# A change to a kernel

A Trainium2 kernel in raw Bass. Each change is traced through the code before it is run; then its result is given, and at the end why.

## The inputs

From the reference program:

~~~python
kernel_name = 'mk_gnn_resnorm_d1_gnn_r8_15c3ff'
~~~

The reference program's inputs, by name, type and shape:

~~~text
x: float32 [1250, 768]
src: int32 [41250]
dst: int32 [41250]
edge_weight1: float32 [41250, 1]
L0_gnn_W_ah: float32 [768, 768]
L0_gnn_b_ah: float32 [768]
L0_gnn_W0: float32 [768, 768]
L0_gnn_a_src0: float32 [4, 192]
L0_gnn_a_dst0: float32 [4, 192]
L0_gnn_b0: float32 [768]
L0_gnn_W1: float32 [768, 768]
L0_gnn_a_src1: float32 [4, 192]
L0_gnn_a_dst1: float32 [4, 192]
L0_gnn_b1: float32 [768]
L0_gnn_W2: float32 [768, 768]
L0_gnn_a_src2: float32 [4, 192]
L0_gnn_a_dst2: float32 [4, 192]
L0_gnn_b2: float32 [768]
L0_gnn_W_out: float32 [2304, 768]
L0_gnn_b_out: float32 [768]
~~~

## The kernel

This version passes the check below. Parts that the changes do not touch are left out, as marked.

~~~python
from contextlib import ExitStack
import concourse.bass as bass
from concourse import mybir
N, D = 1250, 768
LAYERS, HEADS = 3, 4
C = D // HEADS
EDGES = 41250
SLOPE = 0.2
EPS = 1e-05
PT = 125
NT = N // PT
KP = 128
KT = D // KP
LH = LAYERS * HEADS
WD = 25
NW = N // WD
MC = NT * WD
CPW = 8
EPR = 2
SLOT = KP * CPW
EPAD = 2 * EDGES + 2 * SLOT
GE = 33
GP = EDGES // (PT * GE)
PASSES = -(-EDGES // SLOT)
BLOCKS = CPW // EPR * 3
# ... lines 26 to 38 stand in the diff
DEFER = LH - 2
TAKEN = 2 * NT // (PAIRS - 2)
LATE_AT = (5, 14, 16, 18, 20)
PARTS = 2 * LAYERS
SCORES_AT = 15
W0_AT = 15
ROUND_AT = 4
# ... lines 46 to 50 left out
PK = 2 * C // KP
OK = LAYERS * KT
PSLOTS = 5
XSLOTS = 2
VSLOTS = 3
NOBODY = -3.0e38
ROWS16 = (slice(0, 112), slice(112, PT))
HUGE = 1.0e30
MORE_STEPS = 7
# ... lines 60 to 76 stand in the diff
    ds = bass.ds
    h_dram = nc.dram_tensor("h_dram", (N, LH, C), f32).ap()
    as_dram = nc.dram_tensor("as_dram", (LH, N), f32).ap()
    u_dram = nc.dram_tensor("u_dram", (2 * LH, N), f32).ap()
    xs_dram = nc.dram_tensor("xs_dram", (NT, KP, OK, PT), f32).ap()
    with ExitStack() as ctx:
        def sb(name, shape, dt=f32):
            return ctx.enter_context(nc.sbuf_tensor(name, shape, dt))
        def sem(name):
            return ctx.enter_context(nc.semaphore(name))
# ... lines 87 to 90 left out
        R_CNT = region("R_CNT", 6256)
        R_W = region("R_W", 11440)
        R_X1 = region("R_X1", 7504)
        R_XIN = region("R_XIN", 7680)
        R_MASK = region("R_MASK", 6256)
        R_HOUT = region("R_HOUT", 2 * D)
        R_ROWS = region("R_ROWS", OK * D - 6256 - 2 * D)
        R_EXP = region("R_EXP", 5000)
        assert at["R_W"] == at["R_CNT"] + 4 * 6256
        assert at["R_ROWS"] == at["R_MASK"] + 4 * (6256 + 2 * D)
        def rounded(name, region, start, shape):
            return nc.alloc_sbuf_tensor_at(name, [128, *shape], f32r, offset=at[region] + 4 * start)
        def view(region, start, rows, shape, dt=f32):
            size = 1
            for s in shape:
                size *= s
            words = size * (2 if dt in (f16, bf16, u16) else 4) // 4
            v = region[0:rows, start:start + words]
            if dt != f32:
                v = v.bitcast(dt)
            names = "abcd"[:len(shape)]
            if len(shape) > 1:
                v = v.rearrange(f"p ({' '.join(names)}) -> p {' '.join(names)}",
                                **dict(zip(names[1:], shape[1:])))
# ... lines 115 to 152 stand in the diff
        w_at = [(0, 7504)] + [(4808, 2504), (0, 7504)] * 2 + [(4808, 2504)]
        Wl_hi = [rounded("Wl_hi0", "R_EXP", 0, (KT, HALF))]
        Wl_hi += [rounded(f"Wl_hi{n}", "R_W", w_at[n][0], (KT, HALF)) for n in range(1, PARTS)]
        Wl_lo = [rounded(f"Wl_lo{n}", "R_W", w_at[n][1], (KT, HALF)) for n in range(PARTS)]
        w_raw = [view(R_W, w_at[n][1], KP, (KT, HALF))[0] for n in range(PARTS)]
        asB, o = view(R_ROWS, 0, KP, (2, N))
        masked, o = view(R_ROWS, o, PT, (2, N), bf16)
        z, o = view(R_ROWS, o, PT, (2, NT, LH))
        uT, _ = view(R_ROWS, o, 2 * LH, (N,))
        prob = [view(R_W, N * i, PT, (N,))[0] for i in range(PSLOTS)]
        hB, _ = view(R_W, 7576, PT, (2, NT, HW))
        uB0, o = view(R_EXP, 0, KP, (2, N))
        expo, _ = view(R_EXP, o, PT, (XSLOTS, N))
        uB1, o = view(R_X1, 0, KP, (2, N))
        uB = [uB0, uB1]
        masked2, o = view(R_X1, o, PT, (TAKEN, N), bf16)
        uT2, o = view(R_X1, o, 2 * LH, (N,))
        z2, o = view(R_X1, o, PT, (2, NT, LH))
        amax_late, _ = view(R_X1, o, PT, (NT,))
        att, o = view(R_XIN, 0, PT, (NT, 2 * C))
        xsT, _ = view(R_XIN, o, KP, (PK, N))
        Wo_sb = nc.alloc_sbuf_tensor_at("Wo_sb", [128, OK, D], f32, offset=at["R_MASK"])[:]
        Wo_hi = rounded("Wo_hi", "R_CNT", 0, (OK, D))
        Wo_lo = rounded("Wo_lo", "R_MASK", 0, (OK, D))
        xs_first, _ = view(R_EXP, 0, KP, (OK, PT))
        xs_raw = [view(R_W, 7576, KP, (OK, PT))[0], view(R_X1, 0, KP, (OK, PT))[0]]
        xs_hi = [rounded("xs_hi0", "R_XIN", 0, (OK, PT)), rounded("xs_hi1", "R_X1", 2504, (OK, PT))]
        xs_lo = [rounded("xs_lo0", "R_XIN", 2256, (OK, PT)), rounded("xs_lo1", "R_X1", 4760, (OK, PT))]
        early = OK - PK
        xres, _ = view(R_W, 9832, PT, (2, D))
        yt, o = view(R_EXP, 2504, PT, (2, D))
        boB, _ = view(R_EXP, o, PT, (D,))
        yo, _ = view(R_XIN, 4512, PT, (2, D))
        h_outs, _ = view(R_HOUT, 0, 128, (2, D))
        h_out = h_outs[0:PT]
        ident = sb("ident", [128, 128])
# ... lines 189 to 191 left out
        V = u_place[:, 0:KT * 2 * LH].rearrange("p (k h) -> p k h", k=KT)
# ... lines 193 to 196 left out
        b_ah_sb = sb("b_ah_sb", [KP, KT])
# ... lines 198 to 201 left out
        ab = sb("ab", [NW, 3])
        longest = sb("longest", [1, 4], i32)
        table = sb("table", [1, NW + 2], i32)
        block_no = sb("block_no", [1, NW], i32)
# ... lines 206 to 209 left out
        ps = ctx.enter_context(nc.psum_tensor("ps", [128, 8 * BANK], f32))
        bank = lambda b: ps[:, b * BANK:(b + 1) * BANK]
        def out_at(q, t):
            return t * 256 + (3 * BANK if q == 1 and t >= 4 else 0)
        OWN_FIRST = list(range(4, NT)) + list(range(4))
        names = """edges_in small_in consts_made edges_f reach_sb reachT_ps ab_sb rows_ps table_sb
            turn_ps turn_sb ones_ready win_done acc_free stage_sb mask_mm mask_ready
            more_in more_chain more_read more_ones more_ps more_stage more_mm more_mask
            v_made x1_lo asad_ps asadT_ps asadT_sb as_stored
            max_made scores_ready b_pair_sb uT_ps uT_sb u_stored
            late_moved w_in w_hi w_lo h_ps h_sb x_ready exp_done p_ready p_used hB_ones
# ... lines 221 to 226 stand in the diff
        asB_in = [sem("asB_in0"), sem("asB_in1")]
        h_stored = [sem("h_stored0"), sem("h_stored1")]
        uB_in = [sem("uB_in0"), sem("uB_in1")]
        hB_in = [sem("hB_in0"), sem("hB_in1")]
        xs_in = [sem("xs_in0"), sem("xs_in1")]
        res_in = [sem("res_in0"), sem("res_in1")]
        a_in = [sem(f"a_in{l}") for l in range(LAYERS)]
        wv_in = [sem(f"wv_in{i}") for i in range(VSLOTS)]
        out_stored = [sem("out_stored0"), sem("out_stored1")]
# ... lines 236 to 241 left out
            return eng.value_load(block_no[0:1, ds(w, 1)], min_val=0, max_val=NT - 1)
        def w_half(n):
            return W_all[n // 2].rearrange("(k p) f -> p k f", p=KP)[:, :, n % 2 * HALF:(n % 2 + 1) * HALF]
        def acc_cols(w):
            return ps[0:PT, w // 2 % 2 * BANK + w % 2 * MC:w // 2 % 2 * BANK + w % 2 * MC + MC]
        @block.sync
        def _(sp):
# ... lines 249 to 277 stand in the diff
            sp.wait_ge(S["turn_ps"], x1_whole(KT - 1))
            sp.dma_start(w_raw[1], w_half(1)).then_inc(S["w_in"], 16)
            more, each = passes(sp)
            with sp.Fori(0, more) as t:
                with sp.Fori(0, each) as w:
                    sp.wait_ge(S["more_read"], t * NW + w + 1)
                    start = sp.value_load(table[0:1, ds(w, 1)], min_val=0, max_val=EDGES)
                    sp.dma_start(e8[:, 0], edges[:, ds(start + t * SLOT + SLOT, SLOT)].rearrange("s (p i) -> p s i", i=CPW)
                                 ).then_inc(S["more_in"], 16)
            def load_as(hh):
                if hh >= 2:
                    sp.wait_ge(S["max_made"], NT * (hh - 1))
                sp.dma_start(asB[:, hh % 2], as_dram[hh:hh + 1].broadcast_to((KP, N))).then_inc(asB_in[hh % 2], 16)
            sp.wait_ge(S["asadT_sb"], len(GROUPS))
# ... lines 292 to 297 left out
            sp.wait_ge(S["uT_sb"], len(GROUPS))
# ... lines 299 to 301 left out
            def load_u(p, q):
                sp.dma_start(uB[q], uu[ds(2 * p + q, 1)].broadcast_to((KP, 2, N))).then_inc(uB_in[q], 16)
            def load_h(p, q):
                for rows in ROWS16:
                    sp.dma_start(hB[rows, q, :, 0:C].rearrange("n t (o c) -> n t o c", o=1),
                                 h_dram.rearrange("(t n) h c -> n t h c", n=PT)[rows, :, ds(2 * p + q, 1)]
# ... lines 308 to 316 left out
            sp.wait_ge(h_stored[0], 32 * (LAYERS * NT // 2 + 1))
            sp.wait_ge(h_stored[1], 32 * (LAYERS * NT // 2 + 1))
# ... lines 319 to 327 left out
            sp.wait_ge(S["uT_sb"], 2 * len(GROUPS))
            for w in range(2):
                rows = slice(w * LH + DEFER, (w + 1) * LH)
                sp.dma_start(u_dram[rows], uT2[rows]).then_inc(S["u_stored"], 16)
# ... lines 332 to 347 left out
            def store(t):
                sp.wait_ge(S["yo_ready"], t + 1)
                for rows in ROWS16:
                    sp.dma_start(out[t * PT + rows.start:t * PT + rows.stop], yo[rows, t % 2]).then_inc(out_stored[t % 2], 16)
# ... lines 352 to 354 left out
            sp.dma_start(boB, b_out.broadcast_to((PT, D))).then_inc(S["bo_in"], 16)
# ... lines 356 to 367 left out
        def _(pool):
            n = [0]
            def link(ins):
                n[0] += 1
                ins.then_inc(S["pchain"], 1)
                pool.wait_ge(S["pchain"], n[0])
            link(nc.gpsimd.memset(ident[:], 0.0))
            link(nc.gpsimd.affine_select(out=ident[:], in_=ident[:], compare_op=ALU.not_equal, fill=1.0,
                                         base=0, pattern=[[-1, 128]], channel_multiplier=1))
            link(nc.gpsimd.iota(win_hi, pattern=[[WD, NW]], base=WD - 1, channel_multiplier=0,
                                allow_small_or_imprecise_dtypes=True))
            link(nc.gpsimd.iota(win_lo, pattern=[[WD, NW]], base=0, channel_multiplier=0,
                                allow_small_or_imprecise_dtypes=True))
            link(nc.gpsimd.iota(to_end, pattern=[[-GE, GP]], base=EDGES, channel_multiplier=-GP * GE,
                                allow_small_or_imprecise_dtypes=True))
            nc.gpsimd.iota(group_end, pattern=[[GE, GP]], base=GE, channel_multiplier=GP * GE,
# ... lines 384 to 386 left out
            nc.gpsimd.iota(cols.rearrange("p (q c) -> p q c", c=EPR), pattern=[[1, PT], [0, EPR]], base=0,
                           channel_multiplier=0, allow_small_or_imprecise_dtypes=True).then_inc(S["consts_made"], 1)
            nc.gpsimd.tensor_copy(ident16[:], ident[:]).then_inc(S["consts_made"], 1)
# ... lines 390 to 392 left out
            nc.gpsimd.memset(hB[:, :, :, C:HW], 1.0).then_inc(S["hB_ones"], 1)
# ... lines 394 to 400 left out
            pool.sem_inc(S["xs_free"], 1)
            with pool.Fori(0, PAIRS - 2) as p:
                store_pair(p)
            pool.wait_ge(S["max_made"], LH * NT)
            pool.wait_ge(S["u_stored"], 16 * 3)
            pool.dma_start(Wo_sb, W_out.rearrange("(k p) f -> p k f", p=KP)).then_inc(S["wo_in"], 16)
            for p in range(PAIRS - 2, PAIRS):
# ... lines 408 to 430 stand in the diff
                nc.scalar.copy(cntT[:, :, 2 * WD * i:2 * WD * (i + 1)], acc).then_inc(S["acc_free"], 1)
                if 2 * WD * i >= RING:
                    act.wait_ge(S["mask_mm"], (2 * WD * (i + 1) - 1 - RING) // PT + 1)
                o = 2 * WD * i % RING
                nc.scalar.activation(stage[:, :, o:o + 2 * WD], acc, ACT.Relu, bias=1.0, scale=-1.0
                                     ).then_inc(S["stage_sb"], 1)
            def mask_out(out, first, signal):
                flat = out.rearrange("p o n -> p (o n)")
                nc.scalar.activation(flat[:, 0:8 * PT].rearrange("p (b n) -> p b n", b=2),
                                     ps[0:PT, first * BANK:(first + 2) * BANK].rearrange("p (b n) -> p b n", b=2)[:, :, 0:4 * PT],
# ... lines 441 to 463 stand in the diff
            for w in range(NW):
                if w % 2:
                    counts_out(w // 2)
                for i in range(x1_upto(w - 1) // KT, x1_upto(w) // KT):
                    x1_out(i)
                for b in range(NT - 1):
# ... lines 470 to 475 left out
            def round_w(n):
                act.wait_ge(S["w_in"], 16 * n + 16)
                nc.scalar.copy(Wl_hi[n][:], w_raw[n]).then_inc(S["w_hi"], 1)
# ... lines 479 to 483 left out
            act.wait_ge(S["v_made"], 2 * HEADS * KT * LAYERS)
            act.wait_ge(S["asad_ps"], KT)
            for g, (t0, w) in enumerate(GROUPS):
                nc.scalar.copy(asadT[:, t0 * PT:(t0 + w) * PT], bank(2 + g)[0:2 * LH, 0:w * PT]).then_inc(S["asadT_sb"], 1)
# ... lines 488 to 501 left out
            def shifts_out(first, place):
                for i, (g, w) in enumerate(GROUPS):
                    act.wait_ge(S["uT_ps"], first + i + 1)
                    nc.scalar.copy(place[:, g * PT:(g + w) * PT], bank(5 + i)[0:2 * LH, 0:w * PT]).then_inc(S["uT_sb"], 1)
            def h_part(n):
                l, c = n // 2, n % 2
                for t in range(NT):
# ... lines 509 to 512 left out
                    nc.scalar.copy(h_out[:, slot, t % 2 * HALF:(t % 2 + 1) * HALF],
                                   bank((2 * c + t) % 4)[0:PT, 0:HALF]).then_inc(S["h_sb"], 1)
                    if t % 2:
                        act.wait_ge(S["h_sb"], NT * n + t + 5)
                        for rows in ROWS16:
                            act.dma_start(h_dram.rearrange("(t p) (m h) c -> p t m (h c)", p=PT, h=2)
                                          [rows, t - 1:t + 1, n:n + 1],
                                          h_out[rows, slot].rearrange("p (t o f) -> p t o f", t=2, o=1)
# ... lines 521 to 531 left out
            def exp_tile(p, r):
# ... lines 533 to 537 left out
                nc.scalar.activation(prob[r % PSLOTS], expo[:, r % XSLOTS], ACT.Exp,
                                     bias=s02[:, r % NT, ds(2 * p + r // NT, 1)]).then_inc(S["exp_done"], 1)
# ... lines 540 to 543 left out
            def head_out(p, q):
# ... lines 545 to 547 left out
                for t in range(NT):
                    o = out_at(q, t)
                    nc.scalar.activation(att[:, t, q * C:(q + 1) * C], ps[0:PT, o:o + C], ACT.Copy,
                                         scale=rinv[:, q, t:t + 1]).then_inc(S["out_evac"], 1)
            def features(p, k):
                if k == 0:
                    act.wait_ge(S["xs_free"], p + 1)
                    nc.scalar.copy(b_pair[:], b_all_sb[:, ds(PK * p, PK)]).then_inc(S["b_pair_sb"], 1)
                    act.wait_ge(S["b_pair_sb"], p + 1)
                for i, (g, w) in enumerate(GROUPS):
                    act.wait_ge(S["attT_ps"], 9 * p + 3 * k + i + 2)
                    nc.scalar.activation(xsT[:, k, g * PT:(g + w) * PT], bank(5 + i)[:, 0:w * PT], ACT.Relu,
                                         bias=b_pair[:, k:k + 1]).then_inc(S["attT_sb"], 1)
            def pair(p, last, shifts_here=False):
                for r in range(NT, 2 * NT if last else 3 * NT):
                    exp_tile(p, r)
                    if shifts_here and r == NT:
                        shifts_out(len(GROUPS), uT2)
# ... lines 566 to 579 left out
            def round_wo(k):
                nc.scalar.copy(Wo_hi[:, k], Wo_sb[:, k]).then_inc(S["wo_hi"], 1)
# ... lines 582 to 589 left out
            nc.scalar.copy(xs_hi[1][:, 0:early], xs_raw[1][:, 0:early]).then_inc(S["xs_hi"], 1)
            act.wait_ge(S["attT_sb"], 9 * PAIRS + 1)
            nc.scalar.copy(xs_hi[1][:, early:OK], xsT[:, :, PT:2 * PT]).then_inc(S["late_hi"], 1)
            for k in range(HI_FIRST, OK):
                round_wo(k)
            for t in range(NT):
                if 2 <= t + 1 < NT:
# ... lines 597 to 600 left out
                    nc.scalar.copy(xs_hi[(t + 1) % 2][:], xs_raw[(t + 1) % 2]).then_inc(S["xs_hi"], 1)
                act.wait_ge(S["stat_done"], t + 1)
                nc.scalar.activation(rstd[:, t % 2, 0:1], mv[:, t % 2, 1:2], ACT.Sqrt, bias=epsc[:, 0:1]).then_inc(S["std_done"], 1)
        @block.vector
        def _(dve):
            n = [0]
            def link(ins):
                n[0] += 1
                ins.then_inc(S["chain"], 1)
# ... lines 610 to 612 left out
            link(nc.vector.tensor_copy(e_f, e_int))
            groups = e_f.rearrange("p (g e) -> p g e", e=GE)
            link(nc.vector.tensor_reduce(highest, groups, axis=AX.X, op=ALU.max))
            link(nc.vector.tensor_reduce(lowest, groups, axis=AX.X, op=ALU.min))
            dve.wait_ge(S["consts_made"], 1)
            over_w = lambda v: v.unsqueeze(1).broadcast_to((PT, NW, GP))
            over_g = lambda v: v.unsqueeze(2).broadcast_to((PT, NW, GP))
            nc.vector.tensor_tensor(reaches[:, 0], over_w(highest), over_g(win_lo), ALU.is_ge)
            link(nc.vector.tensor_tensor(reaches[:, 1], over_g(win_hi), over_w(lowest), ALU.is_ge))
            nc.vector.tensor_tensor(reaches[:, 0], reaches[:, 0], over_w(to_end), ALU.mult)
            link(nc.vector.tensor_tensor(reaches[:, 1], reaches[:, 1], over_w(group_end), ALU.mult))
            nc.vector.tensor_reduce(reach.rearrange("p s w -> p (s w)"), reaches.rearrange("p s w g -> p (s w) g"),
                                    axis=AX.X, op=ALU.max).then_inc(S["reach_sb"], 1)
            dve.wait_ge(S["reachT_ps"], 1)
            link(nc.vector.tensor_reduce(ab[:, 0:2], bank(2)[0:NW, 0:256].rearrange("p (w c) -> p w c", w=2)[:, :, 0:PT],
                                         axis=AX.X, op=ALU.max))
            nc.vector.tensor_tensor(ab[:, 2:3], ab[:, 0:1], ab[:, 1:2], ALU.add).then_inc(S["ab_sb"], 1)
            dve.wait_ge(S["rows_ps"], 1)
            nc.vector.tensor_scalar(table[0:1, 0:NW], bank(3)[0:1, 0:NW], -1.0, float(EDGES), ALU.mult, ALU.add
                                    ).then_inc(S["table_sb"], 1)
            def reduce_v(l, k):
                i = KT * l + k
                if k == 0:
                    dve.wait_ge(a_in[l], 16)
                dve.wait_ge(wv_in[i % VSLOTS], 16 * (i // VSLOTS + 1))
                for w in range(2):
                    for h in range(HEADS):
                        m = 2 * HEADS * i + HEADS * w + h
                        col = w * LH + l * HEADS + h
# ... lines 642 to 656 stand in the diff
                link(nc.vector.tensor_scalar(j.rearrange("p w h c -> p w (h c)"), s, 1.0 / PT, 0.5 / PT - 0.5, ALU.mult, ALU.add))
                link(nc.vector.tensor_scalar(j, j, MAGIC, -MAGIC, ALU.add, ALU.add))
                nc.vector.scalar_tensor_tensor(out=k3[:, :, :, 2], in0=j, scalar=-float(PT), in1=halves(s),
                                               op0=ALU.mult, op1=ALU.add)
                link(nc.vector.scalar_tensor_tensor(out=t, in0=halves(d), scalar=float(NT), in1=j, op0=ALU.mult, op1=ALU.add))
                at = first.unsqueeze(2).broadcast_to((KP, count, CPW)).rearrange("p w (h c) -> p w h c", c=EPR)
                link(nc.vector.tensor_tensor(k3[:, :, :, 0], t, at, ALU.subtract))
                link(nc.vector.tensor_scalar(k3[:, :, :, 1], k3[:, :, :, 0], -float(PT), None, ALU.add))
            def one_hots(key, slot):
                blocks = BLOCKS
                return nc.vector.tensor_tensor(
# ... lines 668 to 673 stand in the diff
                dve.wait_ge(win_in[i], 16 * (w1 - w0))
                key_columns(e8[:, w0:w1], keys[:, w0:w1], win_at[:, w0:w1], w1 - w0, key_room, link)
                for w in range(w0, w1):
                    if w >= ONES:
                        dve.wait_ge(S["win_done"], w - ONES + 1)
                    one_hots(keys[:, w], ones[:, w % ONES]).then_inc(S["ones_ready"], 1)
                if i == 0:
                    link(nc.vector.tensor_reduce(longest[0:1, 0:1], bank(3)[0:1, NW:2 * NW], axis=AX.X, op=ALU.max))
# ... lines 682 to 689 left out
            def more_counts():
# ... lines 691 to 694 left out
                with dve.Fori(0, more) as t:
                    with dve.Fori(0, each) as w:
                        nth = t * NW + w
                        done = [0]
                        def step(ins):
                            done[0] += 1
                            ins.then_inc(S["more_chain"], 1)
                            dve.wait_ge(S["more_chain"], nth * MORE_STEPS + done[0])
                        dve.wait_ge(S["more_in"], nth * 16 + 16)
                        key_columns(e8[:, 0:1], keys[:, 0:1], win_at[:, ds(w, 1)], 1, key_room_more, step)
# ... lines 705 to 708 left out
                        acc = bank(7)[0:PT, 256:256 + MC].rearrange("p (x j) -> p j x", j=NT)
                        step(nc.vector.tensor_tensor(part, acc, part, ALU.add))
                        dve.wait_ge(S["more_mm"], nth + 1)
                        nc.vector.tensor_scalar(stage_more, cntT[:, :, ds(block_of(dve, w) * PT, PT)], 0.0, None,
                                                ALU.is_equal).then_inc(S["more_stage"], 1)
            def rest_w(n):
                dve.wait_ge(S["w_hi"], n + 1)
# ... lines 716 to 722 stand in the diff
                dve.wait_ge(S["turn_sb"], x1_whole(m))
                dve.wait_ge(S["asad_ps"], m + 1)
                nc.vector.tensor_tensor(x1_lo[:, m], x1T[:, m], x1_hi[:, m].bitcast(f32), ALU.subtract
                                        ).then_inc(S["x1_lo"], 1)
            more_counts()
            rest_w(1)
            dve.wait_ge(S["asadT_ps"], 1)
            link(nc.vector.tensor_copy(asad[:], bank(7)[0:PT, 0:NT * 2 * LH].rearrange("p (t h) -> p t h", t=NT)))
# ... lines 731 to 734 left out
            for hh in range(DEFER):
                dve.wait_ge(asB_in[hh % 2], 16 * (hh // 2 + 1))
                for b in range(NT):
# ... lines 738 to 742 left out
                    nc.vector.tensor_tensor_reduce(out=masked[:, i % 2], in0=mask[:, b], in1=asB[0:PT, hh % 2], scale=1.0,
# ... lines 744 to 778 left out
            def invert(p, q):
                dve.wait_ge(S["p_used"], 2 * NT * p + NT * (q + 1) + PSLOTS)
                dve.wait_ge(S["out_evac"], NT * (2 * p + q + 1) + 1)
                for t0, t1 in ((0, 4), (4, NT)):
                    o = out_at(q, t0)
                    ins = nc.vector.tensor_scalar(rsum[:, q, t0:t1], ps[0:PT, o:o + (t1 - t0) * 256]
                                                  .rearrange("p (t w) -> p t w", w=256)[:, :, C], 1e-16, None, ALU.add)
                ins.then_inc(S["rsum_sb"], 1)
# ... lines 787 to 792 left out
            def late_max(pp, e, j):
                b = e * TAKEN + j
                nc.vector.tensor_tensor_reduce(out=masked2[:, j], in0=mask[:, b], in1=asB[0:PT, pp], scale=1.0,
# ... lines 796 to 851 left out
            for t in range(NT):
# ... lines 853 to 857 left out
                ins = nc.vector.tensor_tensor(yt[:, i].rearrange("p (c f) -> p c f", c=2), y_ps,
                                              boB.rearrange("p (c f) -> p c f", c=2), ALU.add)
                ins.then_inc(S["y_sum"], 1)
# ... lines 861 to 865 left out
                for c in range(2):
                    ins = nc.vector.bn_stats(stats[:, c], yt[:, i, c * HALF:(c + 1) * HALF])
                link(ins)
                nc.vector.bn_aggr(mv[:, i], stats[:].rearrange("p c s -> p (c s)")).then_inc(S["stat_done"], 1)
                dve.wait_ge(S["std_done"], t + 1)
                link(nc.vector.reciprocal(rstd[:, i, 1:2], rstd[:, i, 0:1]))
                if t >= 2:
                    dve.wait_ge(out_stored[i], 32 * (t // 2))
                nc.vector.tensor_scalar(yo[:, i], yt[:, i], mv[:, i, 0:1], rstd[:, i, 1:2], ALU.subtract,
                                        ALU.mult).then_inc(S["yo_ready"], 1)
        @block.tensor
# ... lines 877 to 889 stand in the diff
                    for c in range(EPR):
                        ins = mm(acc, o[:, h, 2, :, c], o[:, h, 0:2, :, c].rearrange("p g q -> p (g q)"),
                                 start=(first and h == 0 and c == 0), stop=(last and h == CPW // EPR - 1 and c == EPR - 1), skip_group_check=True)
                return ins
            def window(w):
                if w % 2 == 0 and w >= 4:
                    pe.wait_ge(S["acc_free"], w // 2 - 1)
                    pe.wait_ge(S["stage_sb"], w // 2 - 1)
                pe.wait_ge(S["ones_ready"], w + 1)
                edge_products(acc_cols(w), ones[:, w % ONES], w % 2 == 0, False)
                mm(acc_cols(w).rearrange("p (x j) -> p x j", j=NT)[:, :, w * WD // PT], ident16[0:PT, 0:PT],
                   ident16[0:PT, w * WD % PT:w * WD % PT + WD], start=False, stop=True, skip_group_check=True
                   ).then_inc(S["win_done"], 1)
            def mask_block(part, first, signal):
                for j in range(NT):
# ... lines 905 to 939 stand in the diff
                for s in range(x1_upto(w - 1), x1_upto(w)):
                    x1_step(s)
                for b in range(NT - 1):
                    if block_after(b) == w:
                        pe.wait_ge(S["stage_sb"], (5 * b + 4) // 2 + 1)
                        pe.wait_ge(S["mask_ready"], 2 * b)
                        mask_block(stage[:, :, b % 2 * PT:(b % 2 + 1) * PT], 2, S["mask_mm"])
            half_way = KT * (x1_upto(NW - 1) // KT + 1)
            for s in range(x1_upto(NW - 1), half_way):
                x1_step(s)
# ... lines 950 to 952 left out
            def scores(k):
                pe.wait_ge(S["turn_sb"], x1_whole(k))
                for g, (t0, w) in enumerate(GROUPS):
                    ins = mm(ps[0:2 * LH, (2 + g) * BANK:(2 + g) * BANK + w * PT], V[:, k], x1T[:, k, t0 * PT:(t0 + w) * PT],
                             start=(k == 0), stop=(k == KT - 1))
                ins.then_inc(S["asad_ps"], 1)
            for s in range(half_way, X1_STEPS):
                x1_step(s)
                if s == KT * SCORES_AT + KT - 1:
                    pe.wait_ge(S["mask_ready"], 2 * NT)
                    pe.wait_ge(S["v_made"], 2 * HEADS * KT * LAYERS)
# ... lines 964 to 967 left out
            def scores_turn():
                pe.wait_ge(S["asadT_sb"], len(GROUPS))
                for t in range(NT):
                    ins = nc.tensor.transpose(bank(7)[0:PT, t * 2 * LH:(t + 1) * 2 * LH], asadT[:, t * PT:(t + 1) * PT],
                                              ident[0:2 * LH, 0:2 * LH])
                ins.then_inc(S["asadT_ps"], 1)
            def more_counts():
                pe.sem_inc(S["more_mm"], 1)
                more, each = passes(pe)
                with pe.Fori(0, more) as t:
                    with pe.Fori(0, each) as w:
                        nth = t * NW + w
                        pe.wait_ge(S["more_ones"], nth + 1)
                        edge_products(bank(7)[0:PT, 256:256 + MC], ones_more, True, True).then_inc(S["more_ps"], 1)
# ... lines 982 to 984 left out
            pe.sem_inc(S["h_sb"], 4)
# ... lines 986 to 988 left out
            pe.wait_ge(S["turn_sb"], x1_whole(KT - 1))
            def h_part(n):
# ... lines 991 to 994 left out
                for t in range(NT):
                    pe.wait_ge(S["h_sb"], NT * n + t + 1)
                    for k in range(KT):
# ... lines 998 to 1000 left out
                        for i, (xx, ww) in enumerate(((x1_hi, Wl_hi), (x1_hi, Wl_lo), (x1_lo, Wl_hi))):
                            ins = mm(bank((2 * c + t) % 4)[0:PT, 0:HALF], xx[:, k, t * PT:(t + 1) * PT], ww[n][:, k],
                                     start=(k == 0 and i == 0), stop=(k == KT - 1 and i == 2))
                    ins.then_inc(S["h_ps"], 1)
# ... lines 1005 to 1009 left out
            def shifts(count):
                pe.wait_ge(S["amax_done"], count)
                for i, (g, w) in enumerate(GROUPS):
                    for tt in range(w):
                        ins = nc.tensor.transpose(bank(5 + i)[0:2 * LH, tt * PT:(tt + 1) * PT], u[:, g + tt],
                                                  ident[0:PT, 0:PT])
                    ins.then_inc(S["uT_ps"], 1)
            for n in range(PARTS):
                h_part(n)
            pe.wait_ge(S["uT_sb"], len(GROUPS))
            pe.wait_ge(S["h_sb"], 4 + PARTS * NT)
            pe.sem_inc(S["attT_ps"], 1)
            def tile(p, r):
# ... lines 1023 to 1027 left out
                for t in OWN_FIRST:
# ... lines 1029 to 1035 left out
                    ins = mm(ps[0:PT, o:o + HW], prob[r % PSLOTS][:, t * PT:(t + 1) * PT], hB[:, q, j],
                             start=(j == 0 and t % 2 == 0), stop=(j == NT - 1), skip_group_check=True)
                ins.then_inc(S["p_used"], 1)
            def features(p, k):
                if k == 0:
                    pe.wait_ge(S["out_evac"], NT * (2 * p + 3) + 1)
                for i, (g, w) in enumerate(GROUPS):
# ... lines 1043 to 1046 left out
                    for t in range(w):
                        ins = nc.tensor.transpose(bank(5 + i)[:, t * PT:(t + 1) * PT],
                                                  att[:, g + t, k * KP:(k + 1) * KP], ident[0:PT, 0:PT])
                    ins.then_inc(S["attT_ps"], 1)
            def pair(p, last, shifts_here=False):
                for r in range(FEAT, 2 * NT if last else 2 * NT + FEAT):
                    if shifts_here and r == NT:
                        pe.wait_ge(S["uT_sb"], 2 * len(GROUPS))
# ... lines 1055 to 1068 left out
            for k in range(OK):
                if k == HEAD_START:
                    for kk in range(PK):
                        features(PAIRS - 1, kk)
                if k == early:
                    pe.wait_ge(S["attT_sb"], 9 * PAIRS + 1)
                for c in range(2):
                    o = (2 + c) * BANK
                    ins = mm(ps[0:PT, o:o + HALF], xs_first[:, k] if k < early else xsT[:, k - early, 0:PT], Wo_sb[:, k, c * HALF:(c + 1) * HALF],
                             start=(k == 0), stop=(k == OK - 1))
                ins.then_inc(S["wo_used"], 1)
            pe.wait_ge(S["wo_used"], OK)
            pe.sem_inc(S["y_ps"], 1)
            for t in range(1, NT):
# ... lines 1083 to 1087 left out
                for k in range(OK):
# ... lines 1089 to 1093 left out
                    for c in range(2):
                        o = ((1 - i) * 2 + c) * BANK
                        half = slice(c * HALF, (c + 1) * HALF)
                        for n, (xx, ww) in enumerate(((xs_hi, Wo_hi), (xs_hi, Wo_lo), (xs_lo, Wo_hi))):
                            ins = mm(ps[0:PT, o:o + HALF], xx[i][:, k], ww[:, k, half],
                                     start=(k == 0 and n == 0), stop=(k == OK - 1 and n == 2))
                ins.then_inc(S["y_ps"], 1)
_OUT = (N, D)
def kernel(**inputs):
    import numpy as np
    import concourse.bacc as bacc
    from concourse.bass_utils import run_bass_kernel_spmd
    i = {k: np.asarray(v) for k, v in inputs.items()}
# ... lines 1107 to 1115 stand in the diff
                           for l in range(LAYERS)]),
        "b_all": np.stack([i[f"{p}b{l}"] for l in range(LAYERS)]).reshape(OK, KP).T,
        "W_out": i[p + "W_out"],
        "b_out": i[p + "b_out"].reshape(1, D),
    }
    arrays = {f"in_{k}": np.ascontiguousarray(v) for k, v in arrays.items()}
    nc = bacc.Bacc("TRN2", target_bir_lowering=False, num_devices=1)
    args = [nc.dram_tensor(k, v.shape, mybir.dt.from_np(v.dtype), kind="ExternalInput").ap()
            for k, v in arrays.items()]
    args.append(nc.dram_tensor("out_0", _OUT, mybir.dt.float32, kind="ExternalOutput").ap())
    gnn_program(nc, *args)
    r = run_bass_kernel_spmd(nc, [arrays], core_ids=[0])
    return r.results[0]["out_0"]
~~~

## The check

Each version is built for the chip and then run in the instruction-level simulator with its race detector on. The run must end, and the outputs must be finite and agree with the reference within bounds. A version can fail by a data race, a semaphore race, a deadlock, NaN or inf, wrong values, a read of memory that it has not written, or a refusal by the build. The simulator fills memory that was never written with NaN and refuses most reads of bytes that still belong to an earlier tile.

## Change 1, to the kernel above

~~~diff
--- before.py
+++ after.py
@@ -26,13 +26,14 @@
 BATCHES = [(0, 2), (2, 8), (8, 18), (18, 28), (28, 38), (38, NW)]
 ONES = 2
 RING = 250
-X1_HEAD = 6
+X1_HEAD = 12
+V_HEAD = 2
+G0_PARTS = 3
 BANK = 512
 COLS = [(c, min(BANK, N - c)) for c in range(0, N, BANK)]
 GROUPS = [(g, min(4, NT - g)) for g in range(0, NT, 4)]
 X1_ORDER = [(m, 0) for m in range(KT)] + [(m, g) for m in range(KT) for g in (1, 2)]
 X1_STEPS = KT * len(X1_ORDER)
-XT_AFTER = (-1, 1, 2)
 HALF = D // 2
 HW = C + 1
 PAIRS = LH // 2
@@ -60,17 +61,13 @@
 MAGIC = 12582912.0
 def x1_upto(w):
     return min(X1_HEAD + w + 1, X1_STEPS)
-def xT_use(g):
-    return KT * g + max(XT_AFTER[g] + 1, 0)
-def x1_use(i):
-    return i + KT * sum(i > a for a in XT_AFTER)
 def x1_whole(m):
-    return x1_use(KT + 2 * m + 1) + 1
+    return KT + 2 * m + 2
 def block_after(b):
     return min(2 * ((WD // 5 * b + 4) // 2) + 3, NW - 1)
 def batch_of(w):
     return [i for i, (a, z) in enumerate(BATCHES) if a <= w < z][0]
-def gnn_program(nc, x, edges, W_ah, b_ah, W_all, a_all, b_all, W_out, b_out, out):
+def gnn_program(nc, x, xT_rows, edges, W_ah, b_ah, W_all, a_all, b_all, W_out, b_out, out):
     f32, f32r, f16, bf16 = mybir.dt.float32, mybir.dt.float32r, mybir.dt.float16, mybir.dt.bfloat16
     i32, u16 = mybir.dt.int32, mybir.dt.uint16
     ALU, ACT, AX = mybir.AluOpType, mybir.ActivationFunctionType, mybir.AxisListType
@@ -115,38 +112,45 @@
             return v, start + words
         cntT, _ = view(R_CNT, 0, PT, (NT, N), u16)
         mask, _ = view(R_MASK, 0, PT, (NT, N), bf16)
-        e_int, o = view(R_X1, 0, PT, (GP * GE,), i32)
-        e_f, o = view(R_X1, o, PT, (GP * GE,))
-        lowest, o = view(R_X1, o, PT, (GP,))
-        highest, o = view(R_X1, o, PT, (GP,))
-        reaches, o = view(R_X1, o, PT, (2, NW, GP))
-        win_lo, o = view(R_X1, o, PT, (NW,))
-        win_hi, o = view(R_X1, o, PT, (NW,))
-        to_end, o = view(R_X1, o, PT, (GP,))
-        group_end, o = view(R_X1, o, PT, (GP,))
-        reach, o = view(R_X1, o, PT, (2, NW))
+        e_int, o = view(R_CNT, 0, PT, (GP * GE,), i32)
+        e_f, o = view(R_CNT, o, PT, (GP * GE,))
+        lowest, o = view(R_CNT, o, PT, (GP,))
+        highest, o = view(R_CNT, o, PT, (GP,))
+        reaches, o = view(R_CNT, o, PT, (2, NW, GP))
+        win_lo, o = view(R_CNT, o, PT, (NW,))
+        win_hi, o = view(R_CNT, o, PT, (NW,))
+        to_end, o = view(R_CNT, o, PT, (GP,))
+        group_end, o = view(R_CNT, o, PT, (GP,))
+        reach, o = view(R_CNT, o, PT, (2, NW))
         x1T, _ = view(R_X1, 0, KP, (KT, N))
         x1_lo = rounded("x1_lo", "R_X1", 0, (KT, N))
-        xin, _ = view(R_XIN, 0, PT, (NT, D))
         x1_hi = rounded("x1_hi", "R_XIN", 0, (KT, N))
-        xT, o = view(R_W, 4, KP, (KT, N))
+        xT, o = [], 4
+        for g0, w in GROUPS:
+            v, o = view(R_W, o, KP, (KT, w * PT))
+            xT.append(v)
         W_ah_sb = []
         for m in range(KT - 1):
             v, o = view(R_W, o, KP, (KT, KP))
             W_ah_sb.append(v)
+        key_t, o = view(R_W, o, KP, (CPW * max(z - a for a, z in BATCHES),))
         stage, o = view(R_ROWS, 0, PT, (NT, RING), f16)
         Wv, o = view(R_ROWS, o, KP, (VSLOTS, D))
-        aB, o = view(R_ROWS, o, KP, (2, D))
+        aB0, o = view(R_ROWS, o, KP, (2, D))
+        aB = [aB0, view(R_HOUT, 0, KP, (2, D))[0]]
         v, o = view(R_ROWS, o, KP, (KT, KP))
         W_ah_sb.append(v)
+        key_j, o = view(R_ROWS, o, KP, (CPW * max(z - a for a, z in BATCHES),))
         ones, o = view(R_EXP, 0, KP, (ONES, BLOCKS * PT * EPR), f16)
         e8, o = view(R_EXP, o, KP, (NW, 2, CPW), i32)
         keys, o = view(R_EXP, o, KP, (NW, BLOCKS * EPR), f16)
         cols, o = view(R_EXP, o, KP, (PT * EPR,), f16)
         win_at, o = view(R_EXP, o, KP, (NW,))
         Wa, o = view(R_EXP, o, KP, (2, C), bf16)
-        key_room_more, o = view(R_EXP, o, KP, (4 * CPW,))
-        key_room, _ = view(R_HOUT, 0, KP, (4 * CPW * max(z - a for a, z in BATCHES),))
+        key_e, o = view(R_EXP, o, KP, (2 * CPW * max(z - a for a, z in BATCHES),))
+        key_room = (key_e, key_j, key_t)
+        key_more, o = view(R_EXP, o, KP, (4 * CPW,))
+        key_room_more = (key_more[:, 0:2 * CPW], key_more[:, 2 * CPW:3 * CPW], key_more[:, 3 * CPW:4 * CPW])
         ones_more, o = view(R_W, 0, KP, (BLOCKS * PT * EPR,), f16)
         stage_more, _ = view(R_W, o, PT, (NT, PT), f16)
         asadT, _ = view(R_ROWS, 2 * N, 2 * LH, (N,))
@@ -221,6 +225,7 @@
             rsum_sb rinv_sb out_evac attT_ps attT_sb xs_stored xs_free u_used wo_in
             first_in late_hi late_lo bo_in wo_hi wo_used wo_lo xs_hi xs_lo res_used y_ps y_sum stat_done std_done yo_ready chain pchain amax_done""".split()
         S = {n: sem(n) for n in names}
+        x0_in = [sem(f"x0_in{i}") for i in range(G0_PARTS)]
         x_in = [sem(f"x_in{g}") for g in range(len(GROUPS))]
         wah_in = [sem(f"wah_in{m}") for m in range(KT)]
         win_in = [sem(f"win_in{i}") for i in range(len(BATCHES))]
@@ -249,29 +254,34 @@
             sp.dma_start(e_int, edges[0:1, 0:EDGES].rearrange("o (p e) -> p (o e)", p=PT)).then_inc(S["edges_in"], 16)
             sp.dma_start(b_ah_sb[:], b_ah).then_inc(S["small_in"], 16)
             sp.dma_start(b_all_sb[:], b_all).then_inc(S["small_in"], 16)
+            def load_a(l):
+                if l >= 2:
+                    sp.wait_ge(S["v_made"], 2 * HEADS * KT * (l - 1))
+                sp.dma_start(aB[l % 2].rearrange("p w f -> p (w f)"),
+                             a_all[l:l + 1].rearrange("l w f -> l (w f)").broadcast_to((KP, 2 * D))).then_inc(a_in[l], 16)
             def load_v(l, k):
                 i = KT * l + k
-                sp.wait_ge(S["v_made"], 2 * HEADS * (i - VSLOTS + 1))
+                if i >= VSLOTS:
+                    sp.wait_ge(S["v_made"], 2 * HEADS * (i - VSLOTS + 1))
                 sp.dma_start(Wv[:, i % VSLOTS], W_all[l, k * KP:(k + 1) * KP]).then_inc(wv_in[i % VSLOTS], 16)
+            load_a(0)
+            for k in range(V_HEAD):
+                load_v(0, k)
             sp.wait_ge(S["table_sb"], 1)
             for i, (w0, w1) in enumerate(BATCHES):
                 with sp.Fori(w0, w1) as w:
                     start = sp.value_load(table[0:1, ds(w, 1)], min_val=0, max_val=EDGES)
                     sp.dma_start(e8[:, ds(w, 1)].rearrange("p o s i -> p (o s) i"),
                                  edges[:, ds(start, SLOT)].rearrange("s (p i) -> p s i", i=CPW)).then_inc(win_in[i], 16)
-                if i == 1:
-                    sp.dma_start(aB.rearrange("p w f -> p (w f)"),
-                                 a_all[0:1].rearrange("l w f -> l (w f)").broadcast_to((KP, 2 * D))).then_inc(a_in[0], 16)
-                    for k in range(VSLOTS):
-                        sp.dma_start(Wv[:, k], W_all[0, k * KP:(k + 1) * KP]).then_inc(wv_in[k], 16)
-            for k in range(VSLOTS, KT):
-                load_v(0, k)
-            for l in range(1, LAYERS):
-                sp.wait_ge(S["v_made"], 2 * HEADS * KT * l)
-                sp.dma_start(aB.rearrange("p w f -> p (w f)"),
-                             a_all[l:l + 1].rearrange("l w f -> l (w f)").broadcast_to((KP, 2 * D))).then_inc(a_in[l], 16)
-                for k in range(KT):
+                if i == 2:
+                    for k in range(V_HEAD, V_HEAD + VSLOTS):
+                        load_v(0, k)
+                    load_a(1)
+            for l in range(LAYERS):
+                for k in range(V_HEAD + VSLOTS if l == 0 else 0, KT):
                     load_v(l, k)
+                    if (l, k) == (1, VSLOTS):
+                        load_a(2)
                     if (l, k) == (2, 0):
                         sp.wait_ge(S["turn_ps"], x1_whole(2))
                         sp.dma_start(w_raw[0], w_half(0)).then_inc(S["w_in"], 16)
@@ -408,23 +418,19 @@
                 store_pair(p)
         @block.scalar
         def _(act):
+            def load_w_ah(m):
+                act.dma_start(W_ah_sb[m].rearrange("p k f -> p (k f)"), W_ah[m]).then_inc(wah_in[m], 16)
             def load_x(g):
                 t0, w = GROUPS[g]
-                for rows in ROWS16:
-                    act.dma_start(xin[rows, t0:t0 + w], x.rearrange("(t p) f -> p t f", p=PT)[rows, t0:t0 + w]
-                                  ).then_inc(x_in[g], 16)
-            def load_w_ah(m):
-                act.dma_start(W_ah_sb[m], W_ah.rearrange("(k p) f -> p k f", p=KP)[:, :, m * KP:(m + 1) * KP]
-                              ).then_inc(wah_in[m], 16)
-            load_x(0)
+                act.dma_start(xT[g].rearrange("p k n -> p (k n)"),
+                              xT_rows[:, KT * PT * t0:KT * PT * (t0 + w)]).then_inc(x_in[g], 16)
             load_w_ah(0)
+            for i in range(G0_PARTS):
+                kk = slice(KT // G0_PARTS * i, KT // G0_PARTS * (i + 1))
+                wide = GROUPS[0][1] * PT
+                act.dma_start(xT[0][:, kk].rearrange("p k n -> p (k n)"),
+                              xT_rows[:, kk.start * wide:kk.stop * wide]).then_inc(x0_in[i], 16)
             load_w_ah(1)
-            load_x(1)
-            load_w_ah(2)
-            load_w_ah(3)
-            load_x(2)
-            load_w_ah(4)
-            load_w_ah(5)
             def counts_out(i):
                 act.wait_ge(S["win_done"], 2 * i + 2)
                 acc = bank(i % 2)[0:PT, 0:2 * MC].rearrange("p (x j) -> p j x", j=NT)
@@ -441,23 +447,17 @@
                                      ACT.Copy, scale=NOBODY).then_inc(signal, 1)
                 nc.scalar.activation(flat[:, 8 * PT:N], bank(first + 2)[0:PT, 0:2 * PT], ACT.Copy, scale=NOBODY
                                      ).then_inc(signal, 1)
-            def xT_out(g):
-                t0, w = GROUPS[g]
-                for k in range(KT):
-                    use = xT_use(g) + k
-                    act.wait_ge(S["turn_ps"], use + 1)
-                    nc.scalar.copy(xT[:, k, t0 * PT:(t0 + w) * PT], bank(5 + use % 3)[:, 0:w * PT]).then_inc(S["turn_sb"], 1)
             def x1_out(i):
                 m, g = X1_ORDER[i]
                 o, w = GROUPS[g][0] * PT, GROUPS[g][1] * PT
-                use = x1_use(i)
-                act.wait_ge(S["turn_ps"], use + 1)
-                nc.scalar.activation(x1T[:, m, o:o + w], bank(5 + use % 3)[:, 0:w], ACT.Relu, bias=b_ah_sb[:, m:m + 1])
-                nc.scalar.activation(x1_hi[:, m, o:o + w], bank(5 + use % 3)[:, 0:w], ACT.Relu, bias=b_ah_sb[:, m:m + 1]
+                act.wait_ge(S["turn_ps"], i + 1)
+                nc.scalar.activation(x1T[:, m, o:o + w], bank(5 + i % 3)[:, 0:w], ACT.Relu, bias=b_ah_sb[:, m:m + 1])
+                nc.scalar.activation(x1_hi[:, m, o:o + w], bank(5 + i % 3)[:, 0:w], ACT.Relu, bias=b_ah_sb[:, m:m + 1]
                                      ).then_inc(S["turn_sb"], 1)
-                if i in XT_AFTER:
-                    xT_out(XT_AFTER.index(i))
-            xT_out(0)
+                if i + 2 < KT:
+                    load_w_ah(i + 2)
+                elif i + 2 - KT < len(GROUPS) - 1:
+                    load_x(i + 3 - KT)
             act.wait_ge(S["small_in"], 32)
             for i in range(X1_HEAD // KT):
                 x1_out(i)
@@ -642,15 +642,15 @@
                         if m >= 2:
                             dve.wait_ge(S["v_made"], m - 1)
                         nc.vector.tensor_tensor_reduce(out=Wa[:, m % 2], in0=Wv[:, i % VSLOTS, h * C:(h + 1) * C],
-                                                       in1=aB[:, w, h * C:(h + 1) * C], scale=1.0, scalar=0.0,
+                                                       in1=aB[l % 2][:, w, h * C:(h + 1) * C], scale=1.0, scalar=0.0,
                                                        op0=ALU.mult, op1=ALU.add, accum_out=V[:, k, col:col + 1]
                                                        ).then_inc(S["v_made"], 1)
             def key_columns(raw, out, first, count, room, link):
                 wide = count * CPW
-                e8f = room[:, 0:2 * wide].rearrange("p (w s i) -> p w s i", w=count, s=2)
+                e8f = room[0][:, 0:2 * wide].rearrange("p (w s i) -> p w s i", w=count, s=2)
                 d, s = e8f[:, :, 0], e8f[:, :, 1]
-                j = room[:, 2 * wide:3 * wide].rearrange("p (w h c) -> p w h c", w=count, c=EPR)
-                t = room[:, 3 * wide:4 * wide].rearrange("p (w h c) -> p w h c", w=count, c=EPR)
+                j = room[1][:, 0:wide].rearrange("p (w h c) -> p w h c", w=count, c=EPR)
+                t = room[2][:, 0:wide].rearrange("p (w h c) -> p w h c", w=count, c=EPR)
                 halves = lambda v: v.rearrange("p w (h c) -> p w h c", c=EPR)
                 k3 = out.rearrange("p w (h g c) -> p w h g c", g=3, c=EPR)
                 link(nc.vector.tensor_copy(e8f, raw))
@@ -668,6 +668,8 @@
                     slot.rearrange("p (b q c) -> p b q c", b=blocks, c=EPR),
                     cols.unsqueeze(1).broadcast_to((KP, blocks, PT * EPR)).rearrange("p b (q c) -> p b q c", c=EPR),
                     key.rearrange("p (b c) -> p b c", c=EPR).unsqueeze(2).broadcast_to((KP, blocks, PT, EPR)), ALU.is_equal)
+            for k in range(V_HEAD):
+                reduce_v(0, k)
             dve.sem_inc(S["more_read"], 1)
             dve.wait_ge(S["consts_made"], 3)
             for i, (w0, w1) in enumerate(BATCHES):
@@ -716,7 +718,7 @@
                 nc.vector.tensor_tensor(Wl_lo[n][:], w_raw[n], Wl_hi[n][:].bitcast(f32), ALU.subtract
                                         ).then_inc(S["w_lo"], 1)
             for l in range(LAYERS):
-                for k in range(KT):
+                for k in range(V_HEAD if l == 0 else 0, KT):
                     reduce_v(l, k)
             rest_w(0)
             for m in range(KT):
@@ -877,13 +879,6 @@
         def _(pe):
             mm = nc.tensor.matmul
             pe.wait_ge(S["consts_made"], 4)
-            pe.wait_ge(S["reach_sb"], 1)
-            for w in range(2):
-                ins = nc.tensor.transpose(bank(2)[0:NW, w * 128:w * 128 + PT], reach[:, w], ident[0:PT, 0:PT])
-            ins.then_inc(S["reachT_ps"], 1)
-            pe.wait_ge(S["ab_sb"], 1)
-            mm(bank(3)[0:1, 0:NW], ab[:, 0:1], ident[0:NW, 0:NW], start=True, stop=True)
-            mm(bank(3)[0:1, NW:2 * NW], ab[:, 2:3], ident[0:NW, 0:NW], start=True, stop=True).then_inc(S["rows_ps"], 1)
             def edge_products(acc, ones, first, last):
                 o = ones.rearrange("p (h g q c) -> p h g q c", g=3, q=PT, c=EPR)
                 for h in range(CPW // EPR):
@@ -905,35 +900,32 @@
                     o = (first + j // 4) * BANK + j % 4 * PT
                     ins = mm(ps[0:PT, o:o + PT], part[:, j], ident16[0:PT, 0:PT], start=True, stop=True)
                 ins.then_inc(signal, 1)
-            def take_turn(use):
-                if use >= 3:
-                    pe.wait_ge(S["turn_sb"], use - 2)
-                return bank(5 + use % 3)
-            def xT_group(g):
-                t0, w = GROUPS[g]
-                pe.wait_ge(x_in[g], 32)
-                for k in range(KT):
-                    place = take_turn(xT_use(g) + k)
-                    for t in range(w):
-                        ins = nc.tensor.transpose(place[:, t * PT:(t + 1) * PT], xin[:, t0 + t, k * KP:(k + 1) * KP],
-                                                  ident[0:PT, 0:PT])
-                    ins.then_inc(S["turn_ps"], 1)
             def x1_step(s):
                 i, k = s // KT, s % KT
                 m, g = X1_ORDER[i]
                 o, w = GROUPS[g][0] * PT, GROUPS[g][1] * PT
                 if k == 0:
-                    take_turn(x1_use(i))
+                    if i >= 3:
+                        pe.wait_ge(S["turn_sb"], i - 2)
                     pe.wait_ge(wah_in[m], 16)
-                    pe.wait_ge(S["turn_sb"], xT_use(g) + KT)
-                ins = mm(bank(5 + x1_use(i) % 3)[:, 0:w], W_ah_sb[m][:, k], xT[:, k, o:o + w],
+                    if g > 0:
+                        pe.wait_ge(x_in[g], 16)
+                if i == 0 and k % (KT // G0_PARTS) == 0:
+                    pe.wait_ge(x0_in[k // (KT // G0_PARTS)], 16)
+                ins = mm(bank(5 + i % 3)[:, 0:w], W_ah_sb[m][:, k], xT[g][:, k],
                          start=(k == 0), stop=(k == KT - 1))
                 if k == KT - 1:
                     ins.then_inc(S["turn_ps"], 1)
-                    if i in XT_AFTER:
-                        xT_group(XT_AFTER.index(i))
-            xT_group(0)
-            for s in range(X1_HEAD):
+            for s in range(KT):
+                x1_step(s)
+            pe.wait_ge(S["reach_sb"], 1)
+            for w in range(2):
+                ins = nc.tensor.transpose(bank(2)[0:NW, w * 128:w * 128 + PT], reach[:, w], ident[0:PT, 0:PT])
+            ins.then_inc(S["reachT_ps"], 1)
+            pe.wait_ge(S["ab_sb"], 1)
+            mm(bank(3)[0:1, 0:NW], ab[:, 0:1], ident[0:NW, 0:NW], start=True, stop=True)
+            mm(bank(3)[0:1, NW:2 * NW], ab[:, 2:3], ident[0:NW, 0:NW], start=True, stop=True).then_inc(S["rows_ps"], 1)
+            for s in range(KT, X1_HEAD):
                 x1_step(s)
             for w in range(NW):
                 window(w)
@@ -1107,9 +1099,11 @@
     p = "L0_gnn_"
     edges = np.full((2, EPAD), -1, np.int32)
     edges[0, 0:EDGES], edges[1, 0:EDGES] = i["dst"], i["src"]
+    xT = i["x"].T.reshape(KT, KP, N).transpose(1, 0, 2)
+    xT = np.concatenate([xT[:, :, t * PT:(t + w) * PT].reshape(KP, KT * w * PT) for t, w in GROUPS], axis=1)
     arrays = {
-        "x": i["x"], "edges": edges,
-        "W_ah": i[p + "W_ah"],
+        "x": i["x"], "xT": xT, "edges": edges,
+        "W_ah": i[p + "W_ah"].reshape(KT, KP, KT, KP).transpose(2, 1, 0, 3).reshape(KT, KP, KT * KP),
         "b_ah": i[p + "b_ah"].reshape(KT, KP).T,
         "W_all": np.stack([i[f"{p}W{l}"] for l in range(LAYERS)]),
         "a_all": np.stack([np.stack([i[f"{p}a_src{l}"].reshape(D), i[f"{p}a_dst{l}"].reshape(D)])
~~~

### Trace

1. Hunks in order.
- Constants: `X1_HEAD` 6→12; `V_HEAD=2`, `G0_PARTS=3` added; `XT_AFTER`, `xT_use`, `x1_use` removed; `x1_whole(m)` = KT+2m+2; new argument `xT_rows`.
- Views: `e_int`…`reach` move from R_X1 to R_CNT; `xin` goes; `xT` becomes three group tiles; `key_room` splits into `key_e` (R_EXP), `key_j` (R_ROWS), `key_t` (R_W); second `aB` slot in R_HOUT.
- Semaphores: `x0_in`, three of them.
- SP: `load_a`, guarded `load_v`, two Wv loads ahead of the table wait.
- ACT: x arrives transposed from the host; `xT_out` goes; later loads are issued from `x1_out`.
- DVE: indexing of `aB` and `room`; `reduce_v(0,0..1)` moved ahead.
- PE: `xT_group` and `take_turn` go; one x1 block runs before the reach transposes.
- Host: `xT` and W_ah layouts.

2. Space. NW=50, GP=10.
- R_CNT: 330+330+10+10+1000+50+50+10+10+100 = 1900 of 6256 words.
- R_W: 4+7500=7504, +5·768=11344, +96 = 11440, exactly its size. The largest batch is (38,50), so 8·12=96.
- R_ROWS: 1250+2304+1536+768+96 = 5954; the region holds 18·768−6256−1536 = 6032.
- R_EXP: 3000+800+600+125+50+192=4767, +192=4959, +32=4991 of 5000.
- R_HOUT: 2·768 = 1536, exact.
Every view fits, and no region grew.

3. Can `cntT` overwrite the edge-scan data now beneath it in R_CNT? The first writer is `counts_out(0)`, behind `act.wait_ge(S["win_done"], 2)`. That follows `ones_ready`, then `win_in`, then `table_sb`, then `rows_ps`, then `ab_sb`, then `reachT_ps`, which PE signals after reading `reach`. The DVE reads of `e_f`, `highest` and `to_end` precede `reach_sb`. The Pool iotas precede `consts_made`, whose increment for `group_end` lies in omitted lines but is untouched. Closed by that chain. R_X1 in turn no longer holds scan data, so an early `x1T` write meets nothing; R_XIN is likewise free for `x1_hi` once `xin` is gone.

4. Host layout. `W_ah` has axes (k,p,m,f), transposed (2,1,0,3) to (m,p,k,f); `W_ah[m]` is [128,768], matching "p k f -> p (k f)". `xT` is (p,k,n); each group concatenates KT·w·125 columns, so group g starts at 6·125·t0, as `load_x` slices it. Parts of group 0 start at kk.start·500. The matmul takes `W_ah_sb[m][:, k]` [128,128] and `xT[g][:, k]` [128,500 or 250]: output 128×500 fp32 fits a bank. Dict order x, xT, edges, W_ah agrees with the signature.

5. Does each x1 step see its data?
- i=0: k=0,2,4 wait `x0_in[0..2]` ≥16; one DMA each. Steps i=1..5 use the same tile after those waits on the same PE stream.
- `x_in[0]` is now neither raised nor waited on. For g=1,2 the wait fell from 32 to 16; `load_x` now issues one DMA instead of two, so 16 is the full count.
- W_ah 0 and 1 load at the start; `x1_out(0..3)` load 2..5; `x1_out(4)` computes 4+3−6=1, `x1_out(5)` loads group 2; i=6 gives 2<2, false. Every load happens once.

6. Do those late loads deadlock? ACT's head runs `x1_out(0)`, `x1_out(1)` (12//6=2). PE gives turn_ps 1 after six steps, serves the scan, then steps 6–11 give 2; neither depends on ACT beyond initial loads. In the loop, PE adds one step per window. Step 17 (i=2) falls at w=5; ACT runs `x1_out(2)` at its w=5 after win_done 6, loading W_ah 4, needed at step 24 (w=12). W_ah 5 comes at w=11, needed at w=18. Group 1 comes at w=17 (step 29), needed at step 36, w=24; group 2 at w=23, needed at step 42, w=30. Each load's prerequisites precede its consumer on PE, so no cycle. Window 4's `acc_free` 1 comes from ACT w=1, after head work already satisfiable.

7. Bank reuse: i uses bank 5+i%3; its previous reader is i−3, whose `turn_sb` count is i−2. PE waits exactly `i - 2` for i≥3. At i=17: bank 7, previous 14, count 15. The reach transposes and rows use banks 2 and 3, apart from ACT's reads of 5–7.

8. Renumbered thresholds. `x1_whole(2)`=12: i=11 is (2,2), so W_ah 0..2 are done before `w_raw[0]` at 7504..9808. `x1_whole(5)`=18 covers all, before `w_raw[1]` overwrites xT at 2504. Both `turn_ps` and `turn_sb` now count i+1, so the other printed users agree. After the windows, `x1_upto(49)`=62, half_way=66; ACT has served i up to 9. ACT's remaining `x1_out` calls are in omitted lines, which cannot be checked.

9. SP attention loads. `load_v(0,3)` and `(0,4)` wait v_made 8 and 16; the DVE head supplies 16 before any batch. `load_v(0,5)` waits 24, supplied after DVE's batches, and all batches have been issued by then. `load_a(1)` needs no wait: slot 1 is R_HOUT, where old `key_room` no longer lives. `load_a(2)` overwrites slot 0 after v_made 48, all of layer 0, and `load_v(1,3)` had waited 56 just before. DVE needs a_in[2] only after layer 1, so that is no cycle. The `h_out` writes follow ACT's `v_made` 144, which ends reads of R_HOUT.

10. Does `key_t` collide with the Pool memset of `hB`? hB's last ones word is 7576+3859=11435, inside 11344..11440, and only the 12-window batch reaches that element. The memset's wait is omitted, but its first word 7768 also lies in W_ah 0 and in `Wl_lo[0]`, used after every window. The printed lines show no path that makes it earlier, though the exact closing line is unseen.

11. DVE forms: `key_columns` uses starts at partition 0, and links separate each write of d, s, j, t from its reader as before. `key_more` slices are 16, 8, 8 words for count 1. In `reduce_v` the head covers m=0..15; the later range starts at `V_HEAD`, so m stays contiguous and the `v_made` m−1 waits for Wa's two slots hold.

12. Weighing: no fault was followed to a failure. The riskiest new access is `cntT` over the scan data, closed by `act.wait_ge(S["win_done"], 2 * i + 2)`; next is `key_t` under hB, resting partly on an unseen wait. The forecast is that the version will pass.

Verdict before the run: it passes the check (chance of passing: 85 in 100).

### Result

The version passed the check. It also gave the right result on a Trainium2 chip.

## Why change 1 passed

A near version failed with a data race:

~~~text
RaceCondition: Single-core race (core 0)
WRITE(R_HOUT) without proper synchronization with prior op READ(R_HOUT) which is DVE instruction #410, but this WRITE is only synchronized with DVE instructions through #406.
Prior Instruction I-2449 : DVE TensorScalarPtr wait:S[more_chain]>=R[DVE_tmp_2446] out=[dt.float16@R_EXP_set+7604:[[10000, 128], [6, 4], [1, 2]]] in=[dt.float32@R_HOUT_set+16:[[1536, 128], [1, 8]], -125, dt.float32@R_HOUT_set+8:[[1536, 128], [1, 8]]] op0=AluOpType.mult reverse0=False op1=AluOpType.add reverse1=False apply_transpose=False is_tensor_scalar_addr=False is_scalar_tensor_tensor=True is_tensor_tensor_scan=False negate_second_output=False 
[cut]
~~~

From that version to this one:

~~~diff
--- before.py
+++ after.py
@@ -150,5 +150,5 @@
         key_e, o = view(R_EXP, o, KP, (2 * CPW * max(z - a for a, z in BATCHES),))
         key_room = (key_e, key_j, key_t)
-        key_more, _ = view(R_HOUT, 0, KP, (4 * CPW,))
+        key_more, o = view(R_EXP, o, KP, (4 * CPW,))
         key_room_more = (key_more[:, 0:2 * CPW], key_more[:, 2 * CPW:3 * CPW], key_more[:, 3 * CPW:4 * CPW])
         ones_more, o = view(R_W, 0, KP, (BLOCKS * PT * EPR,), f16)
~~~

Most exposed is the scratch of the spill loop. `more_counts` runs on DVE after every `reduce_v`. ACT's printed gate on DVE work before its `h_out` copies is `act.wait_ge(S["v_made"], 2 * HEADS * KT * LAYERS)`, 144, which covers DVE's work only through the last `reduce_v` and its `aB` reads. `h_out` lies in R_HOUT.

The near version had `key_more, _ = view(R_HOUT, 0, KP, (4 * CPW,))`. Its message names the read: DVE #410, waiting on `more_chain`, inputs R_HOUT+16 (j) and +8 (s), output R_EXP+7604, which is `keys` (word 3800) plus 4 halves. That is the `scalar_tensor_tensor` of `key_columns` called from `more_counts`. The R_HOUT write is ordered only through #406. The message does not name the writer; likely it is ACT's `nc.scalar.copy(h_out[...])`, let through by its waits while DVE is still in the spill loop.

Here `key_more, o = view(R_EXP, o, KP, (4 * CPW,))` puts the scratch at words 4959 to 4991, outside R_HOUT. After `v_made` reaches 144 no printed DVE instruction reads R_HOUT. The old kernel kept `key_room_more` in R_EXP too. The rule, that a reused buffer's writer must be ordered after its last reader, comes from the message and the code.

The trace in hindsight. Step 9 decided it, with step 2's placement of the 32 words at 4959 to 4991: `v_made` 144 "ends reads of R_HOUT" holds because `key_more` is elsewhere. 

The trace did not say that the spill loop outlives that wait, nor test `key_more` against `expo`, whose words 2500 to 5000 cover it; the writer of `expo` is not printed. Steps 3, 8 and 10 left points to omitted lines: the `group_end` increment, ACT's remaining `x1_out` calls and the wait before the `hB` memset. The pass settles these doubts for the checker, and the right result was also obtained on the chip.

To carry over. When scratch shares a region with a buffer another engine later fills, find the scratch's last reader, late overflow loops included, and check that the filler's wait covers that reader and not only an earlier phase.
